# A change to a kernel

A Trainium2 kernel in raw Bass. Each change is traced through the code before it is run; then its result is given, and at the end why.

## The inputs

From the reference program:

~~~python
kernel_name = 'mk_conv_attn_hybrid_d2_conv_nhwc384_r4_0fae6f'
~~~

The reference program's inputs, by name, type and shape:

~~~text
x: float32 [8, 32, 32, 96]
L0_conv_qkv_w: float32 [96, 288]
L0_conv_qkv_b: float32 [288]
L0_conv_proj_w: float32 [96, 96]
L0_conv_proj_b: float32 [96]
L0_conv_rel_pos_h: float32 [63, 16]
L0_conv_rel_pos_w: float32 [63, 16]
L1_attn_w_attn: float32 [96, 288]
L1_attn_w_proj: float32 [96, 96]
L1_ffn_gate_w: float32 [96, 4]
L1_ffn_gate_b: float32 [4]
L1_ffn_w1: float32 [4, 96, 384]
L1_ffn_b1: float32 [4, 384]
L1_ffn_w2: float32 [4, 384, 96]
L1_ffn_b2: float32 [4, 96]
~~~

## The kernel

This version passes the check below. Parts that the changes do not touch are left out, as marked.

~~~python
from contextlib import ExitStack
import concourse.bass as bass
from concourse import mybir
F32 = mybir.dt.float32
F32R = mybir.dt.float32r
BF16 = mybir.dt.bfloat16
ALU = mybir.AluOpType
ACT = mybir.ActivationFunctionType
AX = mybir.AxisListType.X
B, HS, WS, C = 8, 32, 32, 96
T = HS * WS
NH, HD = 6, 16
P = 128
NT = T // P
HALF = 512
NC = T // HALF
PAIRS = NH // 2
NE, HID = 4, 384
HJ = HID // P
GROUP = C // 32
SCALE = HD ** -0.5
BIG = 1.0e30
WIN = 2 * HS - 1
GN_EPS, LN_EPS, GATE_EPS = 1e-5, 1e-5, 1e-9
REL_STEP = 4
REL_FILLS = HS // REL_STEP
ATT_FILLS = NH * NT
Q_SLOTS = (0, 0, 1, 1, 0, 2)
K_SLOTS = (0, 1, 0, 1, 2, 0)
C_ID, C_GRP, C_TIE, C_S1, C_S2, C_END = 0, 128, 224, 240, 241, 242
STAGES = ("p_gn", "p_qkv0", "gn", "attn1", "p_rel", "lead", "turn", "attn0", "qkv0", "attn0b", "norm", "mix")
LEAD = 8
def max_cols(layer, t, kc):
    return max(0, min(HALF, (t + 1) * P - kc * HALF)) if layer else HALF
def max_steps(layer, heads):
    return [(h, t, kc) for h in heads for t in range(NT) for kc in range(NC) if max_cols(layer, t, kc)]
MAX_STEPS = {"attn0": max_steps(0, range(2, NH)), "attn1": max_steps(1, range(2, NH)), "lead": max_steps(0, range(2))}
PER_PAIR = [len(MAX_STEPS[s]) // (PAIRS - 1) for s in ("attn0", "attn1")]
LEAD_EARLY = 8
MAXES = [("max", i) for i in range(2 * NT)]
MIX = ([("val0", 0), ("val0", 1)] + [("rel", g) for g in range(6)]
# ... lines 42 to 48 left out
    if stage in ("p_gn", "p_qkv0", "p_rel"):
        return kind == "first"
    if stage in ("gn", "qkv0", "rel"):
        return kind in ("first", "second", "body")
    if stage in ("attn1", "turn", "norm", "a"):
        return kind != "first"
    return kind != "last"
def parts(kind):
    return [p for p in ("rel", "a", "next_mix") if there(p, kind)]
def part_of(what):
    return "a" if what[0] in ("up", "down", "back", "gate") else "rel" if what[0] in ("rel", "val0") else "next_mix"
def steps(stage, kind):
    return [x for x in MIX if part_of(x) in parts(kind)]
def fills(stage, kind):
    return [x for x in steps(stage, kind) if x[0] in ("up", "rel", "max", "res", "tr", "qk", "val", "val0")]
def by_act(what):
    return what[0] in ("up", "tr", "val", "val0")
_ATT = {"attn0": 1, "attn1": 1}
_PROJ = {"norm": 1, "next_mix": 1}
_DEN = {"turn": 1, "next_mix": 1}
_GN = {"p_gn": 1, "gn": 1}
_QKV0 = {"p_qkv0": 1, "qkv0": 1}
_LEVELS = {"p_qkv0": 2, "qkv0": 2, "next_mix": 2}
_NORMS = {**_GN, **_PROJ}
INCS = {
    "xt_in": {"gn": 16}, "x0_in": {"attn0": 16}, "out_done": {"a": 16},
    "gstat": _GN, "xnt_gn": _GN,
    "var_ready": _NORMS, "ln_var": _NORMS, "rs0": _NORMS,
    "t_full": {"p_qkv0": 4, "attn1": ATT_FILLS, "p_rel": REL_FILLS, "attn0": 2 * NT, "qkv0": 2,
               "attn0b": ATT_FILLS - 2 * NT, "rel": REL_FILLS + 2, "a": NE * HJ, "next_mix": 6 + 2 * NT},
    "s_full": {**{s: len(m) for s, m in MAX_STEPS.items()}, "norm": 4, "a": 2 * NE},
    "m_full": {"attn1": PAIRS, "lead": 1, "attn0": PAIRS - 1, "a": 1},
    "gsum_full": _GN, "gsum_free": _GN,
# ... lines 82 to 99 left out
for _r in "tsmy":
    INCS[f"{_r}_free"] = dict(INCS[f"{_r}_full"])
INCS["ta_free"] = {"p_qkv0": 2, "rel": 2, "a": NE * HJ, "next_mix": 3}
INCS["t_free"] |= {"p_qkv0": 2, "rel": REL_FILLS, "a": 0, "next_mix": 3 + 2 * NT}
START = 2
def kind_of(it):
    if it is None:
        return "first"
    return "body" if not isinstance(it, int) else {0: "second", B - 2: "pre"}.get(it, "last")
def incs(sem, stage, kind):
    table = INCS[sem]
    if stage == "mix":
        return sum(table.get(p, 0) for p in parts(kind))
    return table.get(stage, 0) if there(stage, kind) else 0
def before(sem, stage, kind):
    return sum(incs(sem, s, kind) for s in STAGES[:STAGES.index(stage)])
def total(sem, kind):
    return before(sem, "mix", kind) + incs(sem, "mix", kind)
PER = {s: total(s, "body") for s in INCS}
def upto(sem, it, stage, n):
    kind = kind_of(it)
    here = START + before(sem, stage, kind) + n
    if it is None:
        return here
    here += total(sem, "first")
    if kind == "second":
        return here
    if kind == "last":
        return here + total(sem, "second") + (B - 3) * PER[sem] + total(sem, "pre")
    return it * PER[sem] + (total(sem, "second") - PER[sem] + here)
def att_t(layer, n):
    return ("attn0b", n - 2 * NT) if layer == 0 and n >= 2 * NT else (f"attn{layer}", n)
def att_m(layer, p):
    return ("attn1", p) if layer else ("attn0", p - 1) if p else ("lead", 0)
def next_layer0(it):
    return kind_of(it) in ("first", "second", "body")
def next_lead(it):
    return kind_of(it) != "last"
def t_slot(stage, n):
    return n % 2
def s_bank(stage, n):
    return n % 2
def q_from(layer, kt):
    return kt * P if layer else 0
def build(nc, x_tok, x_t, consts, hots, masks, w_qkv0, b_qkv0, w_p0, b_p0, rel_h, rel_w, w_qkv1, w_p1, gate_w, gate_b,
          w1, b1, w2, b2, out):
    with ExitStack() as ctx:
        def sb(name, shape, dt=F32):
            return ctx.enter_context(nc.sbuf_tensor(name, shape, dt))
        def ps(name, shape):
            return ctx.enter_context(nc.psum_tensor(name, shape, F32))
        sems = {n: ctx.enter_context(nc.semaphore(n)) for n in INCS}
# ... lines 152 to 159 left out
        t_full = sems["t_full"]
# ... lines 161 to 166 left out
        lvl3 = sems["lvl3"]
# ... lines 168 to 170 left out
        spill_q = sems["spill_q"]
        spill_k = sems["spill_k"]
        qr_in = sems["qr_in"]
        ab_in = sems["ab_in"]
# ... lines 175 to 188 left out
        gate_max_ready = sems["gate_max_ready"]
        gate_exp_ready = sems["gate_exp_ready"]
        dve_chain = sems["dve_chain"]
        t_free = sems["t_free"]
        s_free = sems["s_free"]
        m_free = sems["m_free"]
        y_free = sems["y_free"]
        const_in = ctx.enter_context(nc.semaphore("const_in"))
        setup = ctx.enter_context(nc.semaphore("setup"))
        first_x = ctx.enter_context(nc.semaphore("first_x"))
# ... lines 199 to 201 left out
        ident_b = sb("ident_b", [P, P], BF16)
        mask_q = sb("mask_q", [P, P], BF16)
        mask_k = sb("mask_k", [P, P], BF16)
# ... lines 205 to 221 left out
        split = sb("split", [C, 2, 3, T], BF16)
        resid = sb("resid", [C, T])
        qr = sb("qr", [C + 1, NH, T], BF16)
        kr = sb("kr", [C + 1, NH, T], BF16)
        qa = sb("qa", [P, NH, T], BF16)
        ka = sb("ka", [P, NH, T], BF16)
        qb = sb("qb", [C + 1, NH, T], F32R)
        kb = sb("kb", [C + 1, NH, T], F32R)
# ... lines 230 to 254 left out
        psT = ps("psT", [P, 2, T])
# ... lines 256 to 258 left out
        scr = nc.dram_tensor("scr", [C, 2, 3, T], BF16).ap()
        scr32 = nc.dram_tensor("scr32", [C, 4, T], F32).ap()
        scr_d = scr.rearrange("(h d) s l t -> d s l h t", d=HD)
        scr1 = nc.dram_tensor("scr1", [C, 2, 3, T], BF16).ap()
# ... lines 263 to 276 left out
        def _(sp):
# ... lines 278 to 281 left out
            def fill_slots(dst, src_d, s, slots, heads, done):
                for n, l in enumerate(slots):
                    sp.dma_start(dst[n * HD:(n + 1) * HD, heads, :], src_d[:, s, l, heads]).then_inc(done, 16)
            def gather(it, layer, p):
                sp.wait_ge(o_free, upto("o_free", it, f"attn{layer}", p + 1))
                for hh in range(2):
                    for c in range(NC):
                        h, j = 2 * p + hh, 32 * (2 * hh + c)
                        rows, cols = slice(h * HD, (h + 1) * HD), slice(c * HALF, (c + 1) * HALF)
                        sp.dma_start(au[rows, cols], ot[j:j + HD, p, :]).then_inc(au_in, 16)
                        sp.dma_start(lb[rows, cols], ot[j + HD:j + 2 * HD, p, :]).then_inc(au_in, 16)
            def spill_q0(it, st):
                sp.wait_ge(lvl3, upto("lvl3", it, st, 1))
                sp.dma_start(scr[:, 0], split[:, 0]).then_inc(spill_q, 16)
                sp.wait_ge(wide3, upto("wide3", it, st, 1))
                sp.dma_start(scr32[:, 0:2], qb_raw[0:C, 0:2, :]).then_inc(spill_q, 16)
                sp.wait_ge(lvl3, upto("lvl3", it, st, 2))
                sp.dma_start(scr[:, 1], split[:, 1]).then_inc(spill_k, 16)
                sp.wait_ge(spill_q, upto("spill_q", it, st, 32))
                fill_slots(qr, scr_d, 0, Q_SLOTS, slice(0, NH), qr_in)
            def spill_k0(it, st):
                sp.wait_ge(wide3, upto("wide3", it, st, 2))
                sp.dma_start(scr32[:, 2:4], qb_raw[0:C, 2:4, :]).then_inc(spill_k, 16)
                sp.wait_ge(spill_k, upto("spill_k", it, st, 32))
            def operands0(heads):
                fill_slots(qa, scr_d, 0, Q_SLOTS[:4], heads, ab_in)
                fill_slots(ka, scr_d, 1, K_SLOTS[:4], heads, ab_in)
                for n in range(2):
                    rows = slice(64 + n * HD, 64 + (n + 1) * HD)
                    sp.dma_start(qb_raw[rows, heads, :], scr32_d[:, n, heads]).then_inc(ab_in, 16)
                    sp.dma_start(kb_raw[rows, heads, :], scr32_d[:, 3 - n, heads]).then_inc(ab_in, 16)
            def slots1(it):
                sp.wait_ge(lvl3, upto("lvl3", it, "mix", 1))
# ... lines 315 to 323 left out
            def load_x(row):
                sp.dma_start(xg[0:C, :], x_t[row]).then_inc(xt_in, 16)
            def attention1(it):
                if next_layer0(it):
                    load_x(it + 2)
                for p in range(PAIRS):
                    gather(it, 1, p)
            def attention0(it, row):
                sp.wait_ge(t_free, upto("t_free", it, "attn0", 0))
                sp.dma_start(x0[:, :, :], x_tok[row]).then_inc(x0_in, 16)
                gather(it, 0, 0)
                if next_layer0(it):
                    spill_q0(it, "qkv0")
                gather(it, 0, 1)
                if next_layer0(it):
                    spill_k0(it, "qkv0")
                    operands0(slice(0, 4))
                gather(it, 0, 2)
                if next_layer0(it):
                    operands0(slice(4, NH))
                slots1(it)
            def store(it, row):
                sp.wait_ge(y_free, upto("y_free", it, "mix", NE))
                sp.dma_start(out[row], x2[:, :, :]).then_inc(out_done, 16)
            sp.wait_ge(setup, n_setup)
            sp.dma_start(xg[0:C, :], x_t[0]).then_inc(first_x, 16)
            sp.wait_ge(ta_free, upto("ta_free", None, "p_qkv0", 2))
            load_x(1)
            spill_q0(None, "p_qkv0")
            spill_k0(None, "p_qkv0")
            operands0(slice(0, 4))
            operands0(slice(4, NH))
            attention0(None, 0)
# ... lines 357 to 371 left out
        def _(pe):
            mm = nc.tensor.matmul
            def take_t(it, stage, n):
                pe.wait_ge(t_free, upto("t_free", it, stage, n - 1))
                return psT[:, t_slot(stage, n), :]
# ... lines 377 to 386 left out
            def qk(layer, o, s):
                k, w, x = C + 1 - layer, wqkv[layer], (xg, xnt)[layer]
                for c in range(NC):
                    last = mm(o[0:C, c * HALF:(c + 1) * HALF], w[0:k, s * C:(s + 1) * C],
                              x[0:k, c * HALF:(c + 1) * HALF], start=True, stop=True)
                last.then_inc(t_full, 1)
            def val(layer, o, half):
                k, w, x = C + 1 - layer, wqkv[layer], (xg, xnt)[layer]
                for i in range(4):
                    t = 4 * half + i
                    last = mm(o[:, i * C:(i + 1) * C], x[0:k, t * P:(t + 1) * P], w[0:k, 2 * C:3 * C],
                              start=True, stop=True)
                last.then_inc(t_full, 1)
# ... lines 400 to 409 left out
            def max_scores(it, st, fill):
                h, t, kc = MAX_STEPS[st][fill]
                layer = 1 if st == "attn1" else 0
                n = max_cols(layer, t, kc)
                pe.wait_ge(s_free, upto("s_free", it, st, fill - 1))
                bank = psS[:, s_bank(st, fill), :]
                q, k, rows = ((qa, ka, P), (qr, kr, C))[layer]
                diagonal = layer == 1 and (t + 1) * P <= (kc + 1) * HALF
                last = mm(bank[:, 0:n], q[0:rows, h, t * P:(t + 1) * P], k[0:rows, h, kc * HALF:kc * HALF + n],
                          start=True, stop=not diagonal)
                if diagonal:
                    last = mm(bank[:, n - P:n], ident_b[:, :], mask_q[:, :], start=False, stop=True)
                last.then_inc(s_full, 1)
            def transpose_max(it, layer, p):
                ms, n = att_m(layer, p)
                if layer == 1 and p == 0:
                    pe.wait_ge(t_free, upto("t_free", it, ms, 0))
                else:
                    pe.wait_ge(rowmax, upto("rowmax", it, ms, p if layer else n + 1))
                pe.wait_ge(m_free, upto("m_free", it, ms, n))
                mm(psM[0:2 * NT, 0:P], mrow[:, p % 2, :], ident, is_transpose=True, start=True,
                   stop=True).then_inc(m_full, 1)
            def attention(it, layer):
                st, v = f"attn{layer}", vs[layer]
                def scores(p, kt, hh):
                    h, q0, ks = 2 * p + hh, q_from(layer, kt), slice(kt * P, (kt + 1) * P)
                    o = take_t(it, *att_t(layer, (p * NT + kt) * 2 + hh))
                    for c in range(NC):
                        a, b = max(q0, c * HALF), (c + 1) * HALF
                        if a >= b:
                            continue
                        if layer == 0:
                            mm(o[:, a:b], ka[:, h, ks], qa[:, h, a:b], start=True, stop=False)
                            last = mm(o[:, a:b], kb[:, h, ks], qb[:, h, a:b], start=False, stop=True)
                        else:
                            last = mm(o[:, a:b], kr[:, h, ks], qr[:, h, a:b], start=True, stop=a != q0)
                            if a == q0:
                                last = mm(o[:, a:a + P], ident_b[:, :], mask_k[:, :], start=False, stop=True)
                    last.then_inc(t_full, 1)
                def values(p, kt):
                    q0 = q_from(layer, kt)
                    if kt == 0:
                        pe.wait_ge(o_free, upto("o_free", it, st, p))
                    for hh in range(2):
                        ts, n = att_t(layer, (p * NT + kt) * 2 + hh)
                        pe.wait_ge(t_free, upto("t_free", it, ts, n + 1))
                        for c in range(NC):
                            a, j = max(q0, c * HALF), 32 * (2 * hh + c)
                            if a >= (c + 1) * HALF:
                                continue
                            end = NT if layer == 0 else (c + 1) * HALF // P
                            last = mm(psO[j:j + 2 * HD, a - c * HALF:HALF], v[:, kt, 2 * p + hh, :],
                                      probs[:, (2 * kt + hh) % 4, a:(c + 1) * HALF], start=kt == 0, stop=kt == end - 1)
                        last.then_inc(p_used, 1)
                n = PER_PAIR[layer]
                lead = layer == 1 and next_lead(it)
                if layer == 1:
                    pe.wait_ge(y_free, upto("y_free", it, st, 0))
                    transpose_max(it, 1, 0)
                    pe.wait_ge(l1_in, upto("l1_in", it, "attn1", 0))
                    for fill in range(LEAD):
                        max_scores(it, st, fill)
                for p in range(PAIRS):
                    next_q = layer == 0 and p == 1 and next_layer0(it)
                    skip = LEAD if layer == 1 and p == 0 or next_q else 0
                    ahead = [(st, f) for f in range(p * n + skip, (p + 1) * n)] if p + 1 < PAIRS else []
                    if lead and p:
                        early = range(LEAD_EARLY) if p == 1 else range(LEAD_EARLY, len(MAX_STEPS["lead"]))
                        ahead += [("lead", f) for f in early]
                    cut = [min(len(ahead), len(ahead) * i // (2 * NT - 4)) for i in range(2 * NT + 1)]
                    if next_q:
                        next_qkv(it, "qkv0", n)
                    if layer == 0:
                        pe.wait_ge(negmax_in, upto("negmax_in", it, st, 16 * p))
                    else:
                        pe.wait_ge(negmax_in, upto("negmax_in", it, st, 16 * (p + 1)))
                    for kt in range(NT):
                        for hh in range(2):
                            scores(p, kt, hh)
                            if hh == 1 and kt >= 1:
                                values(p, kt - 1)
                            for stage, fill in ahead[cut[2 * kt + hh]:cut[2 * kt + hh + 1]]:
                                if stage == "lead" and fill == 0:
                                    pe.wait_ge(ab_in, upto("ab_in", it, "lead", 0))
                                max_scores(it, stage, fill)
                        if kt == 1 and layer == 1 and p == 1 and next_layer0(it):
                            group_means(it, "gn")
                        if kt == NT - 2 and p + 1 < PAIRS:
                            transpose_max(it, layer, p + 1)
# ... lines 499 to 538 left out
            def gate_scores(it):
                pe.wait_ge(s_free, upto("s_free", it, "mix", 0))
                pe.wait_ge(m_free, upto("m_free", it, "mix", 0))
                for t in range(NT):
                    last = mm(psM[:, t * NE:(t + 1) * NE], xf[:, t * P:(t + 1) * P], gw[:, :], start=True, stop=True)
                last.then_inc(m_full, 1)
# ... lines 545 to 622 left out
            def group_means(it, st):
                pe.wait_ge(gstat, upto("gstat", it, st, 1))
                mm(psM[0:C, 256:258], group, gst[:, :], start=True, stop=True).then_inc(gsum_full, 1)
            def next_qkv(it, st, first=None):
                def maxima(a, b):
                    for fill in range(first + a, first + b) if first is not None else ():
                        max_scores(it, "attn0", fill)
                pe.wait_ge(xnt_gn, upto("xnt_gn", it, "gn" if st == "qkv0" else "p_gn", 1))
                qk(0, take_t(it, st, 0), 0)
                maxima(0, 2)
                qk(0, take_t(it, st, 1), 1)
                maxima(2, LEAD)
                if st == "p_qkv0":
                    for b in range(2):
                        val(0, take_t(it, st, 2 + b), b)
                    pe.wait_ge(ta_free, upto("ta_free", it, st, 2))
# ... lines 639 to 677 left out
        def _(act):
            A = nc.scalar.activation
            def rstd_guess(it, stage, v, lnv, y):
                act.wait_ge(var_ready, upto("var_ready", it, stage, 1))
                A(lnv, v, ACT.Ln).then_inc(ln_var, 1)
                act.wait_ge(ln_var, upto("ln_var", it, stage, 1))
                A(y, lnv, ACT.Exp, scale=-0.5).then_inc(rs0, 1)
            def exp_table():
                nc.scalar.preload_act_table_set("natural_log_exp_and_others")
            def levels_a(it, stage, layer, s):
                n = s if layer == 0 else fills(stage, kind_of(it)).index(("qk", s))
                if s == 0:
                    act.wait_ge(spill_q, upto("spill_q", it, stage, 0))
                    act.wait_ge(spill_k, upto("spill_k", it, stage, 0))
                act.wait_ge(t_full, upto("t_full", it, stage, n + 1))
                A(split[:, s, 0, :], psT[0:C, t_slot(stage, n), :], ACT.Copy, scale=(1.0, SCALE)[s]).then_inc(lvl1, 1)
            def keep_values(it, stage, layer, b):
                n = 2 + b if stage == "p_qkv0" else fills(stage, kind_of(it)).index(("val" if layer else "val0", b))
                act.wait_ge(t_full, upto("t_full", it, stage, n + 1))
                A(vs[layer][:, 4 * b:4 * b + 4, :, 0:HD],
                  psT[:, t_slot(stage, n), 0:4 * C].rearrange("p (t h d) -> p t h d", t=4, h=NH),
                  ACT.Copy).then_inc(ta_free, 1)
            def levels_b(it, stage, layer, s):
                freed = s + 1
                if layer == 1:
                    fs = fills(stage, kind_of(it))
                    freed = len([f for f in fs[:fs.index(("qk", s)) + 1] if not by_act(f)])
                act.wait_ge(t_free, upto("t_free", it, stage, freed))
                A(split[:, s, 1, :], res_of[s][0:C, :], ACT.Copy).then_inc(lvl2, 1)
            def levels_c(it, stage, s):
                act.wait_ge(lvl1, upto("lvl1", it, stage, s + 1))
                A(wide[:, 2 * s, :], split[:, s, 0, :], ACT.Copy)
                act.wait_ge(lvl3, upto("lvl3", it, stage, s + 1))
                A(wide[:, 2 * s + 1, :], split[:, s, 2, :], ACT.Copy).then_inc(wide3, 1)
            def neg_max(it, layer, p):
                ms, n = att_m(layer, p)
                act.wait_ge(m_full, upto("m_full", it, ms, n + 1))
                act.wait_ge(negmax_in, upto("negmax_in", it, ms, 16 * max(p - 1, 0) if layer else 0))
                A(negm[layer][:, p % 2, :], psM[0:2 * NT, 0:P], ACT.Copy, scale=-1.0).then_inc(m_free, 1)
                act.wait_ge(m_free, upto("m_free", it, ms, n + 1))
                row = (qb_raw, qr)[layer][C:C + 1, 2 * p:2 * p + 2, :]
                act.dma_start(row.rearrange("o h (t q) -> o (h t) q", q=P),
                              negm_raw[layer][:, p % 2, :]).then_inc(negmax_in, 16)
            def attention(it, layer):
                st = f"attn{layer}"
                def evacuate(p):
                    if layer == 0 and p == 0 and it is not None:
                        act.wait_ge(att_ready, upto("att_ready", it, "attn0", 0))
                    act.wait_ge(p_used, upto("p_used", it, st, 2 * NT * (p + 1)))
                    act.wait_ge(au_in, upto("au_in", it, st, 0))
                    A(ot[:, p, :], psO, ACT.Copy).then_inc(o_free, 1)
                if layer == 1:
                    neg_max(it, 1, 0)
                    exp_table()
                for p in range(PAIRS):
                    next_q = layer == 0 and next_layer0(it)
                    if next_q and p == 1:
                        for s in range(2):
                            levels_a(it, "qkv0", 0, s)
                    for kt in range(NT):
                        for hh in range(2):
                            n = (p * NT + kt) * 2 + hh
                            ts, m = att_t(layer, n)
                            act.wait_ge(t_full, upto("t_full", it, ts, m + 1))
                            act.wait_ge(p_used, upto("p_used", it, st, max(n - 3, 0)))
                            q0 = q_from(layer, kt)
                            A(probs[:, n % 4, q0:T], psT[:, t_slot(ts, m), q0:T], ACT.Exp).then_inc(t_free, 1)
                        if kt == 0 and p >= 1:
                            evacuate(p - 1)
                        if kt == NT - 2 and p + 1 < PAIRS:
                            neg_max(it, layer, p + 1)
                        elif kt == NT - 2 and layer == 1 and next_lead(it):
                            neg_max(it, 0, 0)
                        if kt == 1 and p == 1 and layer == 1 and next_layer0(it):
                            rstd_guess(it, "gn", gm[:, 3:4], gm[:, 4:5], gm[:, 5:6])
                        if kt == 2 and p == 0 and layer == 0 and it is not None:
                            den(it, "turn")
                        if layer == 0 and p == PAIRS - 1 and it is not None and kt == 2:
                            rstd_guess(it, "norm", sm[:, 5, :], sm[:, 6, :], sm[:, 7, :])
                        if next_q and p == 1 and kt in (0, 1):
                            levels_b(it, "qkv0", 0, kt)
                        if next_q and p == 1 and kt == 3:
                            levels_c(it, "qkv0", 0)
                        if next_q and p == 2 and kt == 1:
                            levels_c(it, "qkv0", 1)
                evacuate(PAIRS - 1)
            def den(it, stage):
                act.wait_ge(au_in, upto("au_in", it, stage, 0))
                act.wait_ge(lvl3, upto("lvl3", it, stage, 0))
                A(il[:, :], lb[:, :], ACT.Ln).then_inc(lnl, 1)
                act.wait_ge(lnl, upto("lnl", it, stage, 1))
                A(il[:, :], il[:, :], ACT.Exp, scale=-1.0).then_inc(il0, 1)
            def rel(it, stage, g, fill):
                if g == 0:
                    act.wait_ge(spill_q, upto("spill_q", it, stage, 0))
                    act.wait_ge(spill_k, upto("spill_k", it, stage, 0))
                act.wait_ge(t_full, upto("t_full", it, stage, fill + 1))
                rows, cols = rel_views(qa, 64, g, psT[:, t_slot(stage, fill), :])
                A(rows[0], rows[1], ACT.Copy).then_inc(rel_lead, 1)
                A(cols[0], cols[1], ACT.Copy).then_inc(rel_lead, 1)
            def tr(it, stage, layer):
                n = fills(stage, kind_of(it)).index(("tr", layer))
                act.wait_ge(t_full, upto("t_full", it, stage, n + 1))
                A(xnt[0:C, :], psT[0:C, t_slot(stage, n), :], ACT.Copy).then_inc(ta_free, 1)
# ... lines 782 to 859 left out
            def level3(it, stage):
                for s in range(1 if stage == "mix" else 2):
                    pool.wait_ge(lvl2, upto("lvl2", it, stage, s + 1))
                    nc.gpsimd.tensor_tensor(split[:, s, 2, :], res_of[s][0:C, :], split[:, s, 1, :],
                                            ALU.subtract).then_inc(lvl3, 1)
            def den(it):
                g = nc.gpsimd
                pool.wait_ge(il0, upto("il0", it, "turn", 1))
                g.tensor_tensor(lb[:, :], lb[:, :], il[:, :], ALU.mult).then_inc(pool_chain, 1)
                pool.wait_ge(pool_chain, upto("pool_chain", it, "turn", 1))
                g.tensor_tensor(lb[:, :], lb[:, :], il[:, :], ALU.mult).then_inc(pool_chain, 1)
                g.tensor_tensor(att[0:C, :], il[:, :], il[:, :], ALU.add).then_inc(pool_chain, 1)
                pool.wait_ge(pool_chain, upto("pool_chain", it, "turn", 3))
                g.tensor_tensor(il[:, :], att[0:C, :], lb[:, :], ALU.subtract).then_inc(pool_chain, 1)
                pool.wait_ge(pool_chain, upto("pool_chain", it, "turn", 4))
                g.tensor_tensor(att[0:C, :], il[:, :], au[:, :], ALU.mult).then_inc(att_ready, 1)
# ... lines 876 to 889 left out
        def _(dve):
            V = nc.vector
            done = [0]
            def ready(ins):
                done[0] += 1
                ins.then_inc(setup, 1)
                dve.wait_ge(setup, done[0])
# ... lines 897 to 920 left out
            def link(it, stage, ins):
                key = (kind_of(it), stage)
                count[key] = count.get(key, 0) + 1
                ins.then_inc(dve_chain, 1)
                dve.wait_ge(dve_chain, upto("dve_chain", it, stage, count[key]))
            def newton(it, stage, v, y, tmp, out):
                dve.wait_ge(rs0, upto("rs0", it, stage, 1))
                link(it, stage, V.tensor_tensor(tmp, y, y, ALU.mult))
                link(it, stage, V.tensor_tensor(tmp, tmp, v, ALU.mult))
                link(it, stage, V.tensor_scalar(tmp, tmp, -0.5, 1.5, ALU.mult, ALU.add))
                link(it, stage, V.tensor_tensor(out, y, tmp, ALU.mult))
            def group_stats(it, st):
                if st == "p_gn":
                    dve.wait_ge(first_x, 16)
                else:
                    dve.wait_ge(xt_in, upto("xt_in", it, st, 16))
                for c in range(NC):
                    ins = V.bn_stats(gs6[:, c, :], xg[0:C, c * HALF:(c + 1) * HALF])
                link(it, st, ins)
                means = gs6[:, :, :].rearrange("p c (k s) -> p (c k) s", s=3)[:, :, 1]
                sqs = gs6[:, :, :].rearrange("p c (k s) -> p (c k) s", s=3)[:, :, 2]
                link(it, st, V.tensor_tensor(gsm[:, 0:4], means, means, ALU.mult))
                V.reduce_sum(gst[:, 0:1], means, AX)
                V.reduce_sum(gsm[:, 4:5], gsm[:, 0:4], AX)
                link(it, st, V.reduce_sum(gsm[:, 5:6], sqs, AX))
                V.scalar_tensor_tensor(out=gst[:, 1:2], in0=gsm[:, 5:6], scalar=4.0 / T, in1=gsm[:, 4:5],
                                       op0=ALU.mult, op1=ALU.add).then_inc(gstat, 1)
            def group_norm(it, st):
                dve.wait_ge(gsum_full, upto("gsum_full", it, st, 1))
                V.tensor_scalar(gm[:, 0:2], psM[0:C, 256:258], 0.25, None, ALU.mult).then_inc(gsum_free, 1)
                dve.wait_ge(gsum_free, upto("gsum_free", it, st, 1))
                link(it, st, V.scalar_tensor_tensor(out=gm[:, 2:3], in0=gm[:, 0:1], scalar=gm[:, 0:1], in1=gm[:, 1:2],
                                                op0=ALU.mult, op1=ALU.subtract))
                V.tensor_scalar(gm[:, 3:4], gm[:, 2:3], -1.0, GN_EPS, ALU.mult, ALU.add).then_inc(var_ready, 1)
                newton(it, st, gm[:, 3:4], gm[:, 5:6], gm[:, 6:7], gm[:, 7:8])
                V.tensor_scalar(xg[0:C, :], xg[0:C, :], gm[:, 0:1], gm[:, 7:8], ALU.subtract,
                                ALU.mult).then_inc(xnt_gn, 1)
            def residual(it, stage, layer, s):
                n = s if layer == 0 else fills(stage, kind_of(it)).index(("qk", s))
                dve.wait_ge(lvl1, upto("lvl1", it, stage, s + 1))
                if layer == 0 and s == 1:
                    dve.wait_ge(att_ready, upto("att_ready", it, stage, 0))
                V.scalar_tensor_tensor(out=res_of[s][0:C, :], in0=psT[0:C, t_slot(stage, n), :],
                                       scalar=(1.0, SCALE)[s], in1=split[:, s, 0, :], op0=ALU.mult,
                                       op1=ALU.subtract).then_inc(t_free, 1)
            def maxima(it, st, fills):
                layer = 1 if st == "attn1" else 0
                for fill in fills:
                    h, t, kc = MAX_STEPS[st][fill]
                    dve.wait_ge(s_full, upto("s_full", it, st, fill + 1))
                    p = h // 2
                    V.reduce_max(mx[layer][:, p % 2, (h % 2) * NT + t, kc:kc + 1],
                                 psS[:, s_bank(st, fill), 0:max_cols(layer, t, kc)], AX).then_inc(s_free, 1)
                    if (fill + 1) % PER_PAIR[layer] == 0:
                        dve.wait_ge(s_free, upto("s_free", it, st, fill + 1))
                        dve.wait_ge(m_full, upto("m_full", it, st, max(p - 1, 0)))
                        V.tensor_tensor(mrow[:, p % 2, :], mx[layer][:, p % 2, :, 0], mx[layer][:, p % 2, :, 1],
                                        ALU.max).then_inc(rowmax, 1)
            def den(it, st):
                dve.wait_ge(il0, upto("il0", it, st, 1))
                link(it, st, V.tensor_tensor(lb[:, :], lb[:, :], il[:, :], ALU.mult))
                link(it, st, V.scalar_tensor_tensor(out=il[:, :], in0=lb[:, :], scalar=2.0, in1=il[:, :],
                                                op0=ALU.subtract, op1=ALU.mult))
                V.scalar_tensor_tensor(out=att[0:C, :], in0=il[:, :], scalar=-1.0, in1=au[:, :], op0=ALU.mult,
                                       op1=ALU.mult).then_inc(att_ready, 1)
# ... lines 986 to 1026 left out
                def over(row):
                    return row.unsqueeze(2).to_broadcast([P, NT, NE])
# ... lines 1029 to 1071 left out
            def rel(it, stage, g, fill):
                o = psT[:, t_slot(stage, fill), :]
                views = zip(rel_views(qa, 64, g, o), rel_views(qb, 0, g, o))
                for i, (lead, rest) in enumerate(views):
                    dve.wait_ge(rel_lead, upto("rel_lead", it, stage, 2 * g + i + 1))
                    ins = V.tensor_tensor(rest[0], rest[1], lead[0], ALU.subtract)
                ins.then_inc(t_free, 1)
# ... lines 1079 to 1102 left out
            def attention1(it):
                per = PER_PAIR[1]
                maxima(it, "attn1", range(per))
                if next_layer0(it):
                    group_stats(it, "gn")
                    maxima(it, "attn1", range(per, per + 10))
                    group_norm(it, "gn")
                    maxima(it, "attn1", range(per + 10, 2 * per))
                else:
                    maxima(it, "attn1", range(per, 2 * per))
                if next_lead(it):
                    maxima(it, "lead", range(len(MAX_STEPS["lead"])))
            def attention0(it):
                per = PER_PAIR[0]
                if next_layer0(it):
                    maxima(it, "attn0", range(per + 2))
                    for s in range(2):
                        residual(it, "qkv0", 0, s)
                    maxima(it, "attn0", range(per + 2, 2 * per))
                else:
                    maxima(it, "attn0", range(2 * per))
            group_stats(None, "p_gn")
            group_norm(None, "p_gn")
            for s in range(2):
                residual(None, "p_qkv0", 0, s)
            for g in range(REL_FILLS):
                rel(None, "p_rel", g, g)
            group_stats(None, "gn")
            group_norm(None, "gn")
            maxima(None, "lead", range(len(MAX_STEPS["lead"])))
            attention0(None)
            mix(None)
# ... lines 1135 to 1164 left out
def _hots(np):
    key = np.arange(T)
    return np.concatenate([key[None, :] // WS == np.arange(HS)[:, None],
                           key[None, :] % WS == np.arange(WS)[:, None]]).astype(np.float32)
def _masks(np):
    i, j = np.arange(P)[:, None], np.arange(P)[None, :]
    return np.concatenate([np.where(j > i, -BIG, 0), np.where(i > j, -BIG, 0)], 1).astype(np.float32)
def kernel(x, L0_conv_qkv_w, L0_conv_qkv_b, L0_conv_proj_w, L0_conv_proj_b, L0_conv_rel_pos_h, L0_conv_rel_pos_w,
# ... lines 1173 to 1176 left out
    def table(r):
        return np.tile(np.asarray(r)[::-1].T, (len(K_SLOTS), 1))
# ... lines 1179 to 1193 left out
    args = [nc.dram_tensor(n, a.shape, mybir.dt.from_np(a.dtype), kind="ExternalInput").ap()
            for n, a in arrays.items()]
    out = nc.dram_tensor("out", (B, P, NT, C), F32, kind="ExternalOutput").ap()
# ... lines 1197 to 1201 left out
~~~

## The check

Each version is built for the chip and then run in the instruction-level simulator with its race detector on. The run must end, and the outputs must be finite and agree with the reference within bounds. A version can fail by a data race, a semaphore race, a deadlock, NaN or inf, wrong values, a read of memory that it has not written, or a refusal by the build. The simulator fills memory that was never written with NaN and refuses most reads of bytes that still belong to an earlier tile.

## Change 1, to the kernel above

~~~diff
--- before.py
+++ after.py
@@ -30,6 +30,7 @@
 C_ID, C_GRP, C_TIE, C_S1, C_S2, C_END = 0, 128, 224, 240, 241, 242
 STAGES = ("p_gn", "p_qkv0", "gn", "attn1", "p_rel", "lead", "turn", "attn0", "qkv0", "attn0b", "norm", "mix")
 LEAD = 8
+QKV_AT = 2 * NT + 2
 def max_cols(layer, t, kc):
     return max(0, min(HALF, (t + 1) * P - kc * HALF)) if layer else HALF
 def max_steps(layer, heads):
@@ -74,8 +75,8 @@
     "xt_in": {"gn": 16}, "x0_in": {"attn0": 16}, "out_done": {"a": 16},
     "gstat": _GN, "xnt_gn": _GN,
     "var_ready": _NORMS, "ln_var": _NORMS, "rs0": _NORMS,
-    "t_full": {"p_qkv0": 4, "attn1": ATT_FILLS, "p_rel": REL_FILLS, "attn0": 2 * NT, "qkv0": 2,
-               "attn0b": ATT_FILLS - 2 * NT, "rel": REL_FILLS + 2, "a": NE * HJ, "next_mix": 6 + 2 * NT},
+    "t_full": {"p_qkv0": 4, "attn1": ATT_FILLS, "p_rel": REL_FILLS, "attn0": QKV_AT, "qkv0": 2,
+               "attn0b": ATT_FILLS - QKV_AT, "rel": REL_FILLS + 2, "a": NE * HJ, "next_mix": 6 + 2 * NT},
     "s_full": {**{s: len(m) for s, m in MAX_STEPS.items()}, "norm": 4, "a": 2 * NE},
     "m_full": {"attn1": PAIRS, "lead": 1, "attn0": PAIRS - 1, "a": 1},
     "gsum_full": _GN, "gsum_free": _GN,
@@ -128,7 +129,7 @@
         return here + total(sem, "second") + (B - 3) * PER[sem] + total(sem, "pre")
     return it * PER[sem] + (total(sem, "second") - PER[sem] + here)
 def att_t(layer, n):
-    return ("attn0b", n - 2 * NT) if layer == 0 and n >= 2 * NT else (f"attn{layer}", n)
+    return ("attn0b", n - QKV_AT) if layer == 0 and n >= QKV_AT else (f"attn{layer}", n)
 def att_m(layer, p):
     return ("attn1", p) if layer else ("attn0", p - 1) if p else ("lead", 0)
 def next_layer0(it):
@@ -290,18 +291,19 @@
                         rows, cols = slice(h * HD, (h + 1) * HD), slice(c * HALF, (c + 1) * HALF)
                         sp.dma_start(au[rows, cols], ot[j:j + HD, p, :]).then_inc(au_in, 16)
                         sp.dma_start(lb[rows, cols], ot[j + HD:j + 2 * HD, p, :]).then_inc(au_in, 16)
-            def spill_q0(it, st):
+            def spill_levels(it, st):
                 sp.wait_ge(lvl3, upto("lvl3", it, st, 1))
                 sp.dma_start(scr[:, 0], split[:, 0]).then_inc(spill_q, 16)
+                sp.wait_ge(lvl3, upto("lvl3", it, st, 2))
+                sp.dma_start(scr[:, 1], split[:, 1]).then_inc(spill_k, 16)
+                sp.wait_ge(spill_q, upto("spill_q", it, st, 16))
+                fill_slots(qr, scr_d, 0, Q_SLOTS, slice(0, NH), qr_in)
+            def spill_wide(it, st):
                 sp.wait_ge(wide3, upto("wide3", it, st, 1))
                 sp.dma_start(scr32[:, 0:2], qb_raw[0:C, 0:2, :]).then_inc(spill_q, 16)
-                sp.wait_ge(lvl3, upto("lvl3", it, st, 2))
-                sp.dma_start(scr[:, 1], split[:, 1]).then_inc(spill_k, 16)
-                sp.wait_ge(spill_q, upto("spill_q", it, st, 32))
-                fill_slots(qr, scr_d, 0, Q_SLOTS, slice(0, NH), qr_in)
-            def spill_k0(it, st):
                 sp.wait_ge(wide3, upto("wide3", it, st, 2))
                 sp.dma_start(scr32[:, 2:4], qb_raw[0:C, 2:4, :]).then_inc(spill_k, 16)
+                sp.wait_ge(spill_q, upto("spill_q", it, st, 32))
                 sp.wait_ge(spill_k, upto("spill_k", it, st, 32))
             def operands0(heads):
                 fill_slots(qa, scr_d, 0, Q_SLOTS[:4], heads, ab_in)
@@ -333,10 +335,10 @@
                 sp.dma_start(x0[:, :, :], x_tok[row]).then_inc(x0_in, 16)
                 gather(it, 0, 0)
                 if next_layer0(it):
-                    spill_q0(it, "qkv0")
+                    spill_levels(it, "qkv0")
                 gather(it, 0, 1)
                 if next_layer0(it):
-                    spill_k0(it, "qkv0")
+                    spill_wide(it, "qkv0")
                     operands0(slice(0, 4))
                 gather(it, 0, 2)
                 if next_layer0(it):
@@ -349,8 +351,8 @@
             sp.dma_start(xg[0:C, :], x_t[0]).then_inc(first_x, 16)
             sp.wait_ge(ta_free, upto("ta_free", None, "p_qkv0", 2))
             load_x(1)
-            spill_q0(None, "p_qkv0")
-            spill_k0(None, "p_qkv0")
+            spill_levels(None, "p_qkv0")
+            spill_wide(None, "p_qkv0")
             operands0(slice(0, 4))
             operands0(slice(4, NH))
             attention0(None, 0)
@@ -431,21 +433,22 @@
                    stop=True).then_inc(m_full, 1)
             def attention(it, layer):
                 st, v = f"attn{layer}", vs[layer]
-                def scores(p, kt, hh):
+                def scores(p, kt, hh, between):
                     h, q0, ks = 2 * p + hh, q_from(layer, kt), slice(kt * P, (kt + 1) * P)
                     o = take_t(it, *att_t(layer, (p * NT + kt) * 2 + hh))
                     for c in range(NC):
                         a, b = max(q0, c * HALF), (c + 1) * HALF
-                        if a >= b:
-                            continue
-                        if layer == 0:
-                            mm(o[:, a:b], ka[:, h, ks], qa[:, h, a:b], start=True, stop=False)
-                            last = mm(o[:, a:b], kb[:, h, ks], qb[:, h, a:b], start=False, stop=True)
-                        else:
-                            last = mm(o[:, a:b], kr[:, h, ks], qr[:, h, a:b], start=True, stop=a != q0)
-                            if a == q0:
-                                last = mm(o[:, a:a + P], ident_b[:, :], mask_k[:, :], start=False, stop=True)
-                    last.then_inc(t_full, 1)
+                        if a < b:
+                            if layer == 0:
+                                mm(o[:, a:b], ka[:, h, ks], qa[:, h, a:b], start=True, stop=False)
+                                last = mm(o[:, a:b], kb[:, h, ks], qb[:, h, a:b], start=False, stop=True)
+                            else:
+                                last = mm(o[:, a:b], kr[:, h, ks], qr[:, h, a:b], start=True, stop=a != q0)
+                                if a == q0:
+                                    last = mm(o[:, a:a + P], ident_b[:, :], mask_k[:, :], start=False, stop=True)
+                        if c == NC - 1:
+                            last.then_inc(t_full, 1)
+                        between()
                 def values(p, kt):
                     q0 = q_from(layer, kt)
                     if kt == 0:
@@ -471,28 +474,33 @@
                         max_scores(it, st, fill)
                 for p in range(PAIRS):
                     next_q = layer == 0 and p == 1 and next_layer0(it)
-                    skip = LEAD if layer == 1 and p == 0 or next_q else 0
+                    skip = LEAD if layer == 1 and p == 0 else 0
                     ahead = [(st, f) for f in range(p * n + skip, (p + 1) * n)] if p + 1 < PAIRS else []
                     if lead and p:
                         early = range(LEAD_EARLY) if p == 1 else range(LEAD_EARLY, len(MAX_STEPS["lead"]))
                         ahead += [("lead", f) for f in early]
-                    cut = [min(len(ahead), len(ahead) * i // (2 * NT - 4)) for i in range(2 * NT + 1)]
-                    if next_q:
-                        next_qkv(it, "qkv0", n)
+                    points, sent = [0], [0]
+                    def between():
+                        points[0] += 1
+                        until = min(len(ahead), len(ahead) * points[0] // (5 * (NT - 2)))
+                        for stage, fill in ahead[sent[0]:until]:
+                            if stage == "lead" and fill == 0:
+                                pe.wait_ge(ab_in, upto("ab_in", it, "lead", 0))
+                            max_scores(it, stage, fill)
+                        sent[0] = until
                     if layer == 0:
                         pe.wait_ge(negmax_in, upto("negmax_in", it, st, 16 * p))
                     else:
                         pe.wait_ge(negmax_in, upto("negmax_in", it, st, 16 * (p + 1)))
                     for kt in range(NT):
                         for hh in range(2):
-                            scores(p, kt, hh)
-                            if hh == 1 and kt >= 1:
-                                values(p, kt - 1)
-                            for stage, fill in ahead[cut[2 * kt + hh]:cut[2 * kt + hh + 1]]:
-                                if stage == "lead" and fill == 0:
-                                    pe.wait_ge(ab_in, upto("ab_in", it, "lead", 0))
-                                max_scores(it, stage, fill)
-                        if kt == 1 and layer == 1 and p == 1 and next_layer0(it):
+                            scores(p, kt, hh, between)
+                        if kt >= 1:
+                            values(p, kt - 1)
+                        between()
+                        if kt == 0 and next_q:
+                            next_qkv(it, "qkv0")
+                        if kt == 0 and layer == 1 and p == 1 and next_layer0(it):
                             group_means(it, "gn")
                         if kt == NT - 2 and p + 1 < PAIRS:
                             transpose_max(it, layer, p + 1)
@@ -623,15 +631,10 @@
             def group_means(it, st):
                 pe.wait_ge(gstat, upto("gstat", it, st, 1))
                 mm(psM[0:C, 256:258], group, gst[:, :], start=True, stop=True).then_inc(gsum_full, 1)
-            def next_qkv(it, st, first=None):
-                def maxima(a, b):
-                    for fill in range(first + a, first + b) if first is not None else ():
-                        max_scores(it, "attn0", fill)
+            def next_qkv(it, st):
                 pe.wait_ge(xnt_gn, upto("xnt_gn", it, "gn" if st == "qkv0" else "p_gn", 1))
-                qk(0, take_t(it, st, 0), 0)
-                maxima(0, 2)
-                qk(0, take_t(it, st, 1), 1)
-                maxima(2, LEAD)
+                for s in range(2):
+                    qk(0, take_t(it, st, s), s)
                 if st == "p_qkv0":
                     for b in range(2):
                         val(0, take_t(it, st, 2 + b), b)
@@ -731,9 +734,6 @@
                     exp_table()
                 for p in range(PAIRS):
                     next_q = layer == 0 and next_layer0(it)
-                    if next_q and p == 1:
-                        for s in range(2):
-                            levels_a(it, "qkv0", 0, s)
                     for kt in range(NT):
                         for hh in range(2):
                             n = (p * NT + kt) * 2 + hh
@@ -744,19 +744,22 @@
                             A(probs[:, n % 4, q0:T], psT[:, t_slot(ts, m), q0:T], ACT.Exp).then_inc(t_free, 1)
                         if kt == 0 and p >= 1:
                             evacuate(p - 1)
+                        if next_q and p == 1 and kt == 0:
+                            for s in range(2):
+                                levels_a(it, "qkv0", 0, s)
                         if kt == NT - 2 and p + 1 < PAIRS:
                             neg_max(it, layer, p + 1)
                         elif kt == NT - 2 and layer == 1 and next_lead(it):
                             neg_max(it, 0, 0)
-                        if kt == 1 and p == 1 and layer == 1 and next_layer0(it):
+                        if kt == 2 and p == 1 and layer == 1 and next_layer0(it):
                             rstd_guess(it, "gn", gm[:, 3:4], gm[:, 4:5], gm[:, 5:6])
                         if kt == 2 and p == 0 and layer == 0 and it is not None:
                             den(it, "turn")
                         if layer == 0 and p == PAIRS - 1 and it is not None and kt == 2:
                             rstd_guess(it, "norm", sm[:, 5, :], sm[:, 6, :], sm[:, 7, :])
-                        if next_q and p == 1 and kt in (0, 1):
-                            levels_b(it, "qkv0", 0, kt)
-                        if next_q and p == 1 and kt == 3:
+                        if next_q and p == 1 and kt in (1, 2):
+                            levels_b(it, "qkv0", 0, kt - 1)
+                        if next_q and p == 1 and kt == 4:
                             levels_c(it, "qkv0", 0)
                         if next_q and p == 2 and kt == 1:
                             levels_c(it, "qkv0", 1)
@@ -945,13 +948,14 @@
                 link(it, st, V.reduce_sum(gsm[:, 5:6], sqs, AX))
                 V.scalar_tensor_tensor(out=gst[:, 1:2], in0=gsm[:, 5:6], scalar=4.0 / T, in1=gsm[:, 4:5],
                                        op0=ALU.mult, op1=ALU.add).then_inc(gstat, 1)
-            def group_norm(it, st):
+            def group_var(it, st):
                 dve.wait_ge(gsum_full, upto("gsum_full", it, st, 1))
                 V.tensor_scalar(gm[:, 0:2], psM[0:C, 256:258], 0.25, None, ALU.mult).then_inc(gsum_free, 1)
                 dve.wait_ge(gsum_free, upto("gsum_free", it, st, 1))
                 link(it, st, V.scalar_tensor_tensor(out=gm[:, 2:3], in0=gm[:, 0:1], scalar=gm[:, 0:1], in1=gm[:, 1:2],
                                                 op0=ALU.mult, op1=ALU.subtract))
                 V.tensor_scalar(gm[:, 3:4], gm[:, 2:3], -1.0, GN_EPS, ALU.mult, ALU.add).then_inc(var_ready, 1)
+            def group_norm(it, st):
                 newton(it, st, gm[:, 3:4], gm[:, 5:6], gm[:, 6:7], gm[:, 7:8])
                 V.tensor_scalar(xg[0:C, :], xg[0:C, :], gm[:, 0:1], gm[:, 7:8], ALU.subtract,
                                 ALU.mult).then_inc(xnt_gn, 1)
@@ -1105,9 +1109,11 @@
                 maxima(it, "attn1", range(per))
                 if next_layer0(it):
                     group_stats(it, "gn")
-                    maxima(it, "attn1", range(per, per + 10))
+                    maxima(it, "attn1", range(per, per + 6))
+                    group_var(it, "gn")
+                    maxima(it, "attn1", range(per + 6, per + 22))
                     group_norm(it, "gn")
-                    maxima(it, "attn1", range(per + 10, 2 * per))
+                    maxima(it, "attn1", range(per + 22, 2 * per))
                 else:
                     maxima(it, "attn1", range(per, 2 * per))
                 if next_lead(it):
@@ -1115,19 +1121,22 @@
             def attention0(it):
                 per = PER_PAIR[0]
                 if next_layer0(it):
-                    maxima(it, "attn0", range(per + 2))
+                    ahead = per + per * 5 // (5 * (NT - 2))
+                    maxima(it, "attn0", range(ahead))
                     for s in range(2):
                         residual(it, "qkv0", 0, s)
-                    maxima(it, "attn0", range(per + 2, 2 * per))
+                    maxima(it, "attn0", range(ahead, 2 * per))
                 else:
                     maxima(it, "attn0", range(2 * per))
             group_stats(None, "p_gn")
+            group_var(None, "p_gn")
             group_norm(None, "p_gn")
             for s in range(2):
                 residual(None, "p_qkv0", 0, s)
             for g in range(REL_FILLS):
                 rel(None, "p_rel", g, g)
             group_stats(None, "gn")
+            group_var(None, "gn")
             group_norm(None, "gn")
             maxima(None, "lead", range(len(MAX_STEPS["lead"])))
             attention0(None)
~~~

### Trace

1. Hunks in order.
- `QKV_AT = 2 * NT + 2` = 18 is new.
- `INCS["t_full"]`: attn0 goes from 16 to 18 and attn0b from 80 to 78. The loop copies both into `t_free`.
- `att_t` splits at 18.
- SP: `spill_q0`/`spill_k0` become `spill_levels`/`spill_wide` (scr, scr32, qr, `spill_q`, `spill_k`).
- PE `scores` calls `between()` after each half. The maxima (psS, `s_free`) are spread by `points`. `next_qkv` moves after kt 0 of p 1 and loses its own maxima. `group_means` moves to kt 0.
- ACT: `levels_a` moves after kt 0, `levels_b` to kt 1 and 2, `levels_c(0)` to kt 4, and the gn `rstd_guess` to kt 2.
- DVE: `group_norm` is split, and the maxima are cut at 6/22 in attn1 and at `ahead` in attn0.

2. Do the counts and slots agree? PE makes 16 fills in p 0 and two in p 1 kt 0 (n = 16, 17), then `qkv0` 0 and 1, then n = 18 as attn0b 0. The sum is 18 + 2 + 78 = 98, and 16 + 2 + 80 was also 98. All parts are even, so psT slots 0, 1 keep alternating. `att_t(0, 17)` gives ("attn0", 17) and `att_t(0, 18)` gives ("attn0b", 0). The numbering holds.

3. Is the SP wait for `spill_q` 16 sound? Only `scr[:, 0]` has been issued on `spill_q` when `upto("spill_q", it, st, 16)` is waited for. The scr32 DMA that brings the second 16 comes later in SP's own program, so one DMA alone meets the wait. The `qr` fills read only s = 0 of scr. `spill_wide` waits for 32 on both semaphores before `operands0` reads scr and scr32. This closes.

4. Does SP deadlock? `spill_levels` needs `lvl3` 2, which needs `levels_b(1)` at p 1 kt 2. It sits before `gather(it, 0, 1)`, which serves the evacuation of p 1 at p 2 kt 0. `evacuate` waits for `au_in` only at the stage base. No cycle appears.

5. Moved `group_means`: is the psM bank free? At p 1 of layer 1, PE has already waited for `negmax_in` 16 * 2, which follows ACT's `neg_max(1)` read of psM. `gstat` needs DVE maxima 0..23, all sent by the end of p 0. `transpose_max(2)` waits for `rowmax` 2, which DVE produces after `group_var`'s read. This closes.

6. Does the attn1 DVE order block? `per` = 48 / 2 = 24. DVE runs 24..29, then `group_var`, then 30..45, then `group_norm`. ACT gives `rs0` at kt 2. By the end of kt 2 PE has passed 15 points and sent 32 * 15 // 30 = 16 fills, 24..39, whose waits reach maxima 37. DVE clears those before `group_norm`. No deadlock.

7. attn0, p 1: n = 32 and `ahead` holds 32..63. In kt 0 there are two `between` calls per `scores` and one after, five points in all, so `until` = 32 * 5 // 30 = 5 and fills 32..36 are sent. DVE's `ahead` = 32 + 160 // 30 = 37, so it runs maxima 0..36 and then the residuals. The two agree, and nothing blocks.

8. Who increments `t_free` around `qkv0`? ACT's exps do for n = 16 and 17 (relative counts 17, 18). DVE's `residual` 0 and 1 are meant to give 19 and 20. ACT's exp of attn0b 0 is meant to give 21. With two engines incrementing, what keeps attn0b 0's exp after residual 1?
- PE `take_t` for attn0b 0 waits for 18 + 2 - 1 = 19, which is residual 0 only.
- ACT's exp of n = 18 waits for `t_full` of that fill and for `p_used` at n - 3 = 15. Neither depends on residual 1.
- ACT's preceding `levels_a` 0, 1 waits for `t_full` of qkv0. It feeds residual 1 and does not wait for it.

9. Do the interleaved maxima supply the order? `max_scores` waits for `s_free` at fill - 1. During `scores(1, 1, 0)`, point 6 gives `until` 6 (fill 37, waits for 36 maxima, up to index 35) and point 7 gives `until` 7 (fill 38, waits for 37 maxima, up to index 36). DVE's maxima 0..36 all stand before `residual(…, 0)` and `residual(…, 1)`. Neither wait covers a residual.

10. What did the removed block give? In the old code `maxima(2, LEAD)` stood in `next_qkv` before any p 1 score. Fill 32 + 7 = 39 waited for 38 maxima, up to index 37. Old DVE did `range(per + 2)` = 0..33, then both residuals, then 34 onward. That wait proved residual 1 done before PE wrote attn0b 0, so its exp could not overtake. The order went with `maxima(2, LEAD)`.

11. Follow to the effect. PE's `scores(1, 1, 1)` takes attn0b 1 and waits for relative `t_free` 20. The intended meeting is residual 0 plus residual 1. The sequence residual 0 (19), PE fills slot 0, exp of n = 18 (20) also meets it while residual 1 is pending. The two increments come from ACT and DVE and nothing orders them. PE may then write slot 1 while DVE's `residual(…, 1)` still reads `psT[0:C, 1, :]`. The Trainium skill's overview says the engines are independent and are ordered only through semaphores, so likely timing is no cover.

12. Is `levels_b` touched as well? `levels_b(1)` at kt 2 waits for `upto("t_free", it, "qkv0", 2)` = 20, now after the exps of n = 18..21 on ACT itself. Its count no longer stands for residual 1 alone. It adds to the same fault.

13. Remaining places. `levels_c(0)` at p 1 kt 4 writes `wide` 0 and 1, which `spill_wide` reads as `qb_raw` heads 0 and 1, finished with p 0. `levels_c(1)` at p 2 kt 1 covers heads 2 and 3, past after p 1. The definition of `wide` is left out. `group_var` precedes `group_norm` in every call sequence.

14. Weighing. The build, the counts and the progress of queues hold. The fault is the `t_free` wait for attn0b 1, met in the first attention0 with `it` None and again in each pass with a next layer 0. It exists as an ordering gap whichever way the simulated times fall. The psT overlap in slot 1 is its consequence and only arises if the exp wins. The forecast is a semaphore race, with a data race on psT as the second choice.

Verdict before the run: it fails with a semaphore race (chance of passing: 8 in 100).

### Result

The version failed with a semaphore race.

~~~text
SemaphoreRace: PE (I-1110) waits for semaphore $140 t_free >= 32, which can be met by DVE (I-9708) (incremented it to 32) and also by Activation (I-6986) (incremented it to 33): on hardware the wait may pass after either.
~~~

## Trying a fix

Step 11 found it: PE's wait for 32 takes attn0b 1; DVE's `residual` 1 makes 32, ACT's exp of attn0b 0 makes 33. That exp must follow `residual` 1. A wait on ACT after `levels_a` supplies this, covers step 12, and leaves PE's order alone.

~~~diff
--- before.py
+++ after.py
@@ -748,4 +748,5 @@
                             for s in range(2):
                                 levels_a(it, "qkv0", 0, s)
+                            act.wait_ge(t_free, upto("t_free", it, "qkv0", 2))
                         if kt == NT - 2 and p + 1 < PAIRS:
                             neg_max(it, layer, p + 1)
~~~

The exp behind 33 now follows both residuals, so it is ordered after the increments that PE's wait counts, and no total changes. The new risk is a block on ACT. DVE needs fills 32 to 36, both `levels_a` and the earlier `att_ready`, and all are issued before this wait, so none depends on it. A second fault in left-out buffer uses, such as `res_of` or `wide`, remains the main doubt. Chance of passing: 84 in 100.

The patched version passed the check.

The run confirms that the patched version passes; it was not run on a chip. The patch cures the fault, with `residual` 1 before the exp of attn0b 0. It gives up their overlap; PE could wait for 32 before attn0b 0 instead, at the cost of more overlap, or the residuals could have a semaphore of their own. "covers step 12" is false as a second fault: `levels_b(1)` was already ordered after `residual` 1.

## Why change 1 failed

For a wait for at least a count, an increment that it did not count but that can also meet it in place of a counted one is safe only when it is ordered after the wait or after the increments that the wait counted. The simulator's race detector reports the other case. Before the change, the `s_free` waits in `maxima(2, LEAD)` gave that order. A chip could be harmed (not run): PE could write psT slot 1 while DVE reads it, which the Trainium skill's PSUM page calls a bank collision with wrong reads.

The trace in hindsight. The forecast was right. Steps 8 to 11 decided it, and step 10 names the removed protection.

Step 12 is false where it says of `levels_b(1)` "It adds to the same fault". ACT reaches it after `t_full` for n = 20. PE sends that fill after point 8 (32 * 8 // 30 = 8), so after fill 39, which waited for 38 maxima. DVE issues maximum 37 after `residual` 1, so that residual is already ordered there.

Step 13 left the definition of `wide` open. Steps 1 and 2 miscount `attn0b`: `ATT_FILLS` is `NH * NT` = 48, so it goes from 32 to 30, not from 80 to 78, and the sums are 18 + 2 + 30 = 50 and 16 + 2 + 32 = 50, not 98. The sum is still unchanged and all parts are still even, so step 2's conclusion on numbering and slots stands. The pass agrees with that conclusion and with steps 3 to 7 in the simulator. Step 14's second choice, the psT overlap, was not reported; the patched version excludes it, since PE's wait for attn0b 1 can no longer be met without `residual` 1.

To carry over. When filler work between two producers' increments of one semaphore is moved or removed, check whether its waits were what ordered those increments. Then recount which engine's increment can meet each later wait.
